# A change to a kernel

A Trainium2 kernel in raw Bass. Each change is traced through the code before it is run; then its result is given, and at the end why.

## The inputs

From the reference program:

~~~python
kernel_name = 'mk_xattn_ffn_d2_seqx_r4_1ce000'
~~~

The reference program's inputs, by name, type and shape:

~~~text
x: float32 [16, 128, 256]
ctx_1024: float32 [16, 128, 256]
L0_xattn_igate_kernel: float32 [768, 4]
L0_xattn_igate_bias: float32 [4]
L0_xattn_fgate_kernel: float32 [768, 4]
L0_xattn_fgate_bias: float32 [4]
L0_xattn_outnorm_scale: float32 [256]
L0_ffn_w_gate: float32 [768, 256]
L0_ffn_w_up: float32 [768, 256]
L0_ffn_w_down: float32 [256, 768]
L1_xattn_w_q: float32 [256, 256]
L1_xattn_b_q: float32 [256]
L1_xattn_w_k: float32 [256, 256]
L1_xattn_b_k: float32 [256]
L1_xattn_w_v: float32 [256, 256]
L1_xattn_b_v: float32 [256]
L1_xattn_w_o: float32 [256, 256]
L1_xattn_b_o: float32 [256]
L1_ffn_w_router: float32 [256, 8]
L1_ffn_wi: float32 [8, 256, 1024]
L1_ffn_wo: float32 [8, 1024, 256]
~~~

## The kernel

This version passes the check below. Parts that the changes do not touch are left out, as marked.

~~~python
from contextlib import ExitStack
import numpy as np
import concourse.bass as bass
from concourse import mybir
F32 = mybir.dt.float32
BF16 = mybir.dt.bfloat16
I32 = mybir.dt.int32
U32 = mybir.dt.uint32
I16 = mybir.dt.int16
U16 = mybir.dt.uint16
ALU = mybir.AluOpType
ACT = mybir.ActivationFunctionType
AX = mybir.AxisListType
P = 128
# ... lines 15 to 31 left out
    last = first + 2 * turns if turns else first
# ... lines 33 to 59 left out
def build(nc, A, out):
    x_d = A["x"].rearrange("b s d -> s b d")
    ctx_d = A["ctx_1024"].rearrange("b s d -> s b d")
    NB, S, D = A["x"].shape
    KD = D // P
# ... lines 65 to 81 left out
    with ctx:
# ... lines 83 to 103 left out
        bq = sb("bq", [P, KD])
# ... lines 105 to 111 left out
        XC4 = [F3[:, o:o + 1024].rearrange("p (k n) -> p k n", k=KD) for o in (512, 2048)]
        wT = [sb("wTq", [P, KD, D])[:, :, :], F3[:, 2048:2560].rearrange("p (k d) -> p k d", k=KD),
# ... lines 114 to 118 left out
        XIT = sb("XIT", [P, KD * NB * S])
# ... lines 120 to 159 left out
        XITv = XIT[:, :].rearrange("p (k n) -> p k n", k=KD)
# ... lines 161 to 183 left out
        s3 = sb("s3", [P, NB * NH0])
        var = sb("var", [P, NB * NH0])
        lnv = sb("lnv", [P, NB * NH0])
        yv = sb("yv", [P, NB * NH0])
        GA = view(HALF + 4096 + 4608 + 2048, NB, 2 * NH0)
        AG = sb("AG", [P, NB, 2 * NH0])
        lf = view(11248, NB, NH0)
        az = view(11312, NB, NH0)
        ez = view(11376, NB, NH0)
        Acol = view(11440, NB, NH0)
        aT = view(10864, P)[0:NB * NH0]
        mT = view(10992, P)[0:NB * NH0]
        zT = view(11120, P)[0:NB * NH0]
        nm = sb("nm", [P, NB, NH0])
        nmx = view(11504, NB, NH0)
        den = sb("den", [P, 2, NB * NH0])
        am = sb("am", [P, 2, 24])
        gm = sb("gm", [P, 2])
        gr = sb("gr", [2, 2])
        gd = sb("gd", [2, 2])
        sc = sb("sc", [P, 32])
        wam, wsc, winv = (view(10432 + 144 * n, 3, 48) for n in range(3))
        rm = sb("rm", [P, 2, NH1])
        rs = sb("rs", [P, 2, NH1])
        LG = XR[:, :, D:]
        r1 = sb("r1", [P, NB])
        gcol = sb("gcol", [P, 2, 3])
        token = sb("token", [P, NE, 3], U32)
        OHs = XIT[:, 0:128].bitcast(BF16)
        cum = XIT[:, 128:256].bitcast(BF16)
        tmp = XIT[:, 256:512].rearrange("p (g e k t) -> p g e k t", g=NG, e=NE, k=TOPK)
        OH = OHs.rearrange("p (g e k t) -> p k g t e", g=NG, e=NE, k=TOPK)
        q1 = XIT[:, 1280:1408].rearrange("p (b e) -> p b e", b=NB)
        rank8 = XIT[:, 1408:1536].rearrange("p (b e) -> p b e", b=NB)
        place = XIT[:, 1536:1664].rearrange("p (g e t) -> p g e t", g=NG, e=NE)
        segm = XIT[:, 1792:2048]
        LW = XIT[:, 2240:2368].rearrange("p (b e) -> p b e", b=NB)
        cidx_f = XIT[:, 2592:2592 + NG * SELW].rearrange("p (g c) -> p g c", g=NG)
        digits = XIT[:, 3072:3456].bitcast(BF16).rearrange("p (u c) -> p u c", u=2)
        ids_f = XIT[:, 2560:2560 + 2 * NB].rearrange("p (b c) -> p b c", b=NB)
        pA = ctx.enter_context(nc.psum_tensor("pA", [P, 4, 512], F32))
        pB = ctx.enter_context(nc.psum_tensor("pB", [P, 2, 512], F32))
        pC = ctx.enter_context(nc.psum_tensor("pC", [P, 2, 512], F32))
        ps = [pA[:, i, :] for i in range(4)] + [pB[:, i, :] for i in range(2)] + [pC[:, i, :] for i in range(2)]
        S_ = {}
        class Sems:
            def __getitem__(self, name):
                if name not in S_:
                    S_[name] = sem(name)
                return S_[name]
        s = Sems()
        block = ctx.enter_context(nc.Block())
        def chain(eng, name):
            count = [0]
            def link(ins):
                count[0] += 1
                ins.then_inc(s[name], 1)
                eng.wait_ge(s[name], count[0])
            return link
        XQ = 4
        W_ORDER = (10, 11, 0, 1, 2, 3, 4, 5, 6, 7, 8, 9, 12)
        WB = 3 * 48 // NB
        W1 = NB - 4
        LATE = range(2, 10)
        GATE_DVE = (0, 1, 2, 4, 5, 8, 11, 12)
        ORDER = (0, 1, 10, 2, 3, 4, 11, 12, 13, 14, 5, 6, 15, 7, 8, 9)
        OWN = (0, 1, 11, 15)
        def W_b(b):
            return WN[:, :, :].rearrange("p m (k c) -> p (m k) c", c=BLK)[:, cols(b, WB), :]
        def S_b(t, b):
            return t[:, :, :].rearrange("p m k -> p (m k)")[:, cols(b, WB)]
        def pair(p, r):
            return (T, Cu)[p % 2][:, r, :]
# ... lines 257 to 263 stand in the diff
        @block.sync
        def _(sp):
            def bcast(dst, src):
                sp.dma_start(dst, src.partition_broadcast(P)).then_inc(s["small_in"], 16)
            def late(dst, src):
                sp.dma_start(dst, src.partition_broadcast(P)).then_inc(s["late_in"], 16)
            def quarter(dst, src, q, name):
                sp.dma_start(dst[:, 4 * q:4 * q + 4, :], src[:, 4 * q:4 * q + 4, :]).then_inc(s[name], 16)
            for q in range(XQ):
                quarter(X, x_d, q, f"x_in{q}")
            gk = wgate
            sp.dma_start(gk[:, :, 0:NH0], A["L0_xattn_igate_kernel"].rearrange("(k p) h -> p k h", p=P)).then_inc(s["small_in"], 16)
            sp.dma_start(gk[:, :, NH0:2 * NH0], A["L0_xattn_fgate_kernel"].rearrange("(k p) h -> p k h", p=P)).then_inc(s["small_in"], 16)
            bcast(gb[:, 0:NH0], A["L0_xattn_igate_bias"])
            bcast(gb[:, NH0:], A["L0_xattn_fgate_bias"])
            quarter(CX, ctx_d, 0, "c_in0")
            quarter(CX, ctx_d, 1, "c_in1")
            quarter(CX, ctx_d, 2, "c_in2")
            quarter(CX, ctx_d, 3, "c_in3")
            sp.dma_start(WN[:, 0, :].rearrange("p (t d) -> p t d", t=FT), A["L0_ffn_w_up"].rearrange("(t p) d -> p t d", p=P)).then_inc(s["wbig_in"], 16)
            sp.dma_start(WN[:, 1, :].rearrange("p (t d) -> p t d", t=FT), A["L0_ffn_w_gate"].rearrange("(t p) d -> p t d", p=P)).then_inc(s["wbig_in"], 16)
            sp.dma_start(WN[:, 2, :].rearrange("p (t d) -> p t d", t=KD), A["L0_ffn_w_down"].rearrange("(t p) d -> p t d", p=P)).then_inc(s["wbig_in"], 16)
            late(oscale[:, :], A["L0_xattn_outnorm_scale"])
            late(bv[:, :], A["L1_xattn_b_v"])
            late(bo[:, :], A["L1_xattn_b_o"])
            sp.dma_start(bk[:, :], A["L1_xattn_b_k"].rearrange("(k p) -> p k", p=P), allow_slow_non_contiguous=True).then_inc(s["late_in"], 16)
            sp.dma_start(bq[:, :], A["L1_xattn_b_q"].rearrange("(k p) -> p k", p=P), allow_slow_non_contiguous=True).then_inc(s["late_in"], 16)
            sp.dma_start(wrt[:, :, :], A["L1_ffn_w_router"].rearrange("(k p) e -> p k e", p=P)).then_inc(s["late_in"], 16)
            for k in range(KD):
                for e in range(2):
                    sp.dma_start(LN[:, 3, k, :].rearrange("p (j e x) -> p j e x", j=4, e=2)[:, :, e],
                                 A["L1_xattn_w_o"].rearrange("(k p) (e j x) -> k p e j x", p=P, e=2, j=4)[k, :, e]).then_inc(s["wo_in"], 16)
            for n, nme in ((1, "k"), (2, "v"), (0, "q")):
                sp.dma_start(LN[:, n], A[f"L1_xattn_w_{nme}"].rearrange("(k p) d -> p k d", p=P)).then_inc(s[f"w{nme}_in"], 16)
            def weights_in(e, u, h):
                if isinstance(e, int) and e < 2:
                    sp.wait_ge(s["u_again"], len(LATE))
                free_after(sp, s["h_done"], e, NFT)
                sp.dma_start(WI[:, u], A["L1_ffn_wi"][bass.ds(e, 1)].squeeze(0).rearrange("(k p) f -> p k f", p=P)).then_inc(s[f"wi_in{u}"], 16)
            def weights_out(e, u, h):
                free_after(sp, s["ec_done"], e, 3)
                sp.dma_start(WO[:, u], A["L1_ffn_wo"][bass.ds(e, 1)].squeeze(0).rearrange("(k p) f -> p k f", p=P)).then_inc(s[f"wo_in{u}"], 16)
            weights_in(0, 0, 0)
            weights_out(0, 0, 0)
            weights_in(1, 1, 0)
            weights_out(1, 1, 0)
            for q in range(XQ):
                sp.wait_ge(s["x3_ready"], 4 * q + 4)
                sp.dma_start(out.rearrange("b s d -> s b d")[:, 4 * q:4 * q + 4, :], X[:, 4 * q:4 * q + 4, :]).then_inc(s["x3_out"], 16)
            xr = xr_d.rearrange("(b p) d -> p b d", p=P)
            for q in range(XQ):
                if q == 1:
                    sp.wait_ge(s["xr_act"], 4)
                else:
                    sp.wait_ge(s["xr_ready"], (2, 0, 4, 6)[q])
                sp.dma_start(xr[:, 4 * q:4 * q + 4, 0:D], XR[:, 4 * q:4 * q + 4, 0:D]).then_inc(s["xr_out"], 16)
            sp.wait_ge(s["probs"], 1)
            sp.dma_start(xr[:, :, D:], LG[:, :, :]).then_inc(s["xr_out"], 16)
            def both(e, u, h):
                if isinstance(e, int) and e < 2:
                    return
                weights_in(e, u, h)
                weights_out(e, u, h)
            steps(sp, NE, [(both, 0)])
            sp.wait_ge(s["rows_out"], 16 * 3 * NE)
            sp.wait_ge(s["x3_out"], 16 * XQ)
        @block.gpsimd
        def _(pool):
            link = chain(pool, "pool_chain")
            nc.gpsimd.memset(ones[:, :], 1.0)
            nc.gpsimd.memset(onesb[:, :], 1.0)
            nc.gpsimd.memset(ids[:, :], 0.0)
            nc.gpsimd.memset(zT[:, :], 0.0)
# ... lines 337 to 433 left out
        def _(act):
            link = chain(act, "act_chain")
            def rsqrt(k, n, lo=0):
                act.wait_ge(s["ln_var"], k + 1)
                link(nc.scalar.activation(lnv[:, lo:lo + n], var[:, lo:lo + n], ACT.Ln))
                nc.scalar.activation(yv[:, lo:lo + n], lnv[:, lo:lo + n], ACT.Exp, scale=-0.5).then_inc(s["ln_y"], 1)
            nc.scalar.preload_act_table_set("natural_log_exp_and_others")
            rsqrt(0, NB)
            def xt_keep(p):
                act.wait_ge(s["tx_done"], p + 1)
                nc.scalar.activation(XITv[:, :, 2 * p * P:(2 * p + 2) * P], ps[p % 2][:, :].rearrange("p (k n) -> p k n", k=KD), ACT.Copy, scale=0.125).then_inc(s["xt_ready"], 1)
# ... lines 445 to 454 left out
            link(nc.scalar.activation(ez[:, :, :], az[:, :, :], ACT.Exp, scale=-1.0))
            nc.scalar.activation(ez[:, :, :], ez[:, :, :], ACT.Ln, bias=1.0).then_inc(s["fgate_act"], 1)
            act.wait_ge(s["fgate_dve"], 5)
            nc.scalar.activation(nm[:, :, :], nmx[:, :, :], ACT.Exp, scale=-1.0).then_inc(s["fgate_act"], 1)
            def decay(b, u, h):
                act.wait_ge(s["mb_done"], b + 1)
                free_after(act, s["c_ready"], b)
                for n in range(NH0):
                    last = nc.scalar.activation(HD[:, u, 2 * (n % 2) + n // 2, :], ps[2 + u][:, n * P:(n + 1) * P], ACT.Exp,
                                                bias=AG[:, b, NH0 + n:NH0 + n + 1], scale=-1.0)
# ... lines 465 to 475 left out
            for i in range(2):
                n = W_ORDER[i]
                act.wait_ge(s["wtr_done"], i + 1)
                nc.scalar.activation(wT[n - 9], ps[2 + i % 2][:, :].rearrange("p (k c) -> p k c", k=2), ACT.Copy).then_inc(s["wtr_copied"], 1)
            rsqrt(1, NB * NH0)
            act.wait_ge(s["head_stat"], 1)
            def head_norm(b, u, h):
                for n in range(NH0 - 1):
                    last = nc.scalar.activation(at(HU, b)[:, n, 0:DH0], at(HU, b)[:, n, 0:DH0], ACT.Identity, scale=rstd[:, cols(b * NH0 + n, 1)], bias=s2[:, cols(b * NH0 + n, 1)])
                last.then_inc(s["h_normed"], 1)
            def keys(c):
                act.wait_ge(s["v_done"], 2 * c + 2)
                for e in range(KD):
                    nc.scalar.activation(KT[:, e, 512 * c:512 * c + 512], (pA, pB)[c % 2][:, e, :], ACT.Identity, bias=bk[:, e:e + 1]).then_inc(s["k_kept"], 1)
            def weights_copy(i):
# ... lines 491 to 494 left out
                else:
                    dst = wT[n - 9]
# ... lines 497 to 508 left out
            def copy_x(b):
                act.wait_ge(s["tr3_done"], b + 1)
                nc.scalar.activation(XITv[:, :, b * P:(b + 1) * P], ps[b % 2][:, 0:2 * P].rearrange("p (k n) -> p k n", k=2), ACT.Copy).then_inc(s["xit_ready"], 1)
# ... lines 512 to 526 left out
            def g_to_int(b):
                if b >= 4:
                    act.wait_ge(s["gs_done"], b - 3)
                nc.scalar.activation(GI[:, b % 4], F_b(G, b), ACT.Copy, scale=sc[:, 7:8]).then_inc(s["g_int_act"], 1)
            def sigmoid(b):
# ... lines 532 to 538 left out
                nc.scalar.activation(SG[:, b % 2], GI[:, b % 4], ACT.Sigmoid, scale=sc[:, 5:6]).then_inc(s["sig"], 1)
            def sig_round(b):
# ... lines 541 to 543 left out
                nc.scalar.activation(SI[:, b % 2], SG[:, b % 2], ACT.Copy, scale=65536.0).then_inc(s["sig_int"], 1)
# ... lines 545 to 561 left out
            def up_int(i, b, u):
                if i >= 3:
                    act.wait_ge(s["prod"], i - 2)
                nc.scalar.activation(UI_3[u], F_b(U, b), ACT.Abs if b in LATE else ACT.Copy, scale=sc[:, 27:28]).then_inc(s["u_int"], 1)
            def g2_int(i, b, u):
                if i >= 3:
                    act.wait_ge(s["prod"], i - 2)
                nc.scalar.activation(G2_3[u], F_b(G, b), ACT.Abs if b in LATE else ACT.Copy, scale=sc[:, 26:27]).then_inc(s["g2_int"], 1)
            for i, b in enumerate(ORDER):
                if b not in OWN:
                    up_int(i, b, i % 3)
                g2_int(i, b, i % 3)
            def again(n, u):
                act.wait_ge(s["prod"], NB)
                if n >= 2:
                    act.wait_ge(s["prod_again"], n - 1)
                nc.scalar.activation(G2[:, u], F_b(G, LATE[n]), ACT.Copy, scale=sc[:, 26:27])
                nc.scalar.activation(UI[:, u], F_b(U, LATE[n]), ACT.Copy, scale=sc[:, 27:28]).then_inc(s["u_again"], 1)
            def o_late(n):
                act.wait_ge(s["prod_again"], n + 1)
                if n >= 1:
                    act.wait_ge(s["oi_ready"], LATE[n])
                nc.scalar.activation(OI[:, :, :], F_b(U, LATE[n]), ACT.Copy, scale=sc[:, 13:14]).then_inc(s["o_int"], 1)
            again(0, 0)
            again(1, 1)
            act.wait_ge(s["sc_out"], 1)
            for n in range(len(LATE)):
                o_late(n)
                if n + 2 < len(LATE):
                    again(n + 2, n % 2)
            def xt_copy(p):
                act.wait_ge(s["c_tr"], p + 1)
                c = p // 2
                if c >= 2:
                    act.wait_ge(s["c_q"], 2 * c - 2)
                nc.scalar.activation(XC4[c % 2][:, :, (p % 2) * 2 * P:(p % 2 + 1) * 2 * P], ps[TURN_BANK[p]][:, :].rearrange("p (k n) -> p k n", k=KD), ACT.Copy).then_inc(s["c_xt"], 1)
            def q_out(c, e):
                act.wait_ge(s["c_q"], 2 * c + e + 1)
                nc.scalar.activation(XITv[:, e, 512 * c:512 * c + 512], ps[QUERY_BANK[c][e]][:, :], ACT.Identity, scale=0.25, bias=bq[:, e:e + 1]).then_inc(s["qt_ready"], 1)
            rsqrt(3, 8)
            xt_copy(0)
            xt_copy(1)
            rsqrt(4, 4, 8)
            xt_copy(2)
            q_out(0, 0)
            q_out(0, 1)
            xt_copy(3)
            def exps(b, u, e):
                act.wait_ge(s["s_sub"], 2 * b + e + 1)
                part = PR[:, u, e * NH1 // 2:(e + 1) * NH1 // 2, :]
                nc.scalar.activation(part, part, ACT.Exp).then_inc(s["p_ready"], 1)
            def os_copy(b, u):
                act.wait_ge(s["pv_done"], b + 1)
                free_after(act, s["o_tr"], b)
                nc.scalar.activation(OS[:, u], ps[5 if b < NB - 1 else 0][:, :].rearrange("p (t n) -> p t n", t=4), ACT.Copy).then_inc(s["os_ready"], 1)
            def pt_copy(b, u, g):
                if g == 0:
                    free_after(act, s["pv_done"], b)
                act.wait_ge(s["pt_tr"], b * 4 + g + 1)
                bank = pC[:, BANK_OF[g], :] if b < NB - 1 else ps[g][:, :]
                nc.scalar.activation(PT[:, u, 4 * g:4 * g + 4, :], bank.rearrange("p (k n) -> p k n", k=4), ACT.Copy).then_inc(s["pt_ready"], 1)
            def at_copy(b, u):
                act.wait_ge(s["a_tr"], b + 1)
                free_after(act, s["o_done"], b)
                nc.scalar.activation(AT[:, u], ps[OUT_BANK[b]][:, 0:2 * P].rearrange("p (k n) -> p k n", k=2), ACT.Copy).then_inc(s["at_ready"], 1)
            def xt4(p):
                act.wait_ge(s["d_tr"], p + 1)
                nc.scalar.activation(KT[:, :, 2 * p * P:(2 * p + 2) * P], ps[1 + p % 2][:, :].rearrange("p (k n) -> p k n", k=KD), ACT.Copy).then_inc(s["d_xt"], 1)
            def norm4_act(b):
                nc.scalar.activation(XR[:, b, 0:D], at(X, b), ACT.Identity, scale=rstd[:, b:b + 1], bias=s2[:, b:b + 1]).then_inc(s["xr_act"], 1)
            def lt_copy():
                act.wait_ge(s["d_lg"], 1)
                nc.scalar.activation(XCT[:, 0].rearrange("p k n -> p (k n)"), ps[3][:, :], ACT.Copy).then_inc(s["d_lt"], 1)
# ... lines 635 to 640 stand in the diff
            q_out(1, 1)
# ... lines 642 to 647 stand in the diff
                    q_out(2, 1)
                if 0 <= y < NB:
                    pt_copy(y, y % 2, 0)
                if t == 1:
                    q_out(2, 0)
                if t == 2:
                    xt_copy(6)
                if t == 4:
# ... lines 656 to 663 stand in the diff
                if x < NB:
                    exps(x, x % 2, 0)
                if 0 <= y < NB:
# ... lines 667 to 674 stand in the diff
            pt_copy(NB - 1, u, 1)
            pt_copy(NB - 1, u, 2)
            pt_copy(NB - 1, u, 3)
            os_copy(NB - 2, 1 - u)
            at_copy(NB - 3, u)
            os_copy(NB - 1, u)
            act.wait_ge(s["xr_ready"], 1)
            norm4_act(4)
            norm4_act(5)
            at_copy(NB - 2, 1 - u)
            at_copy(NB - 1, u)
            norm4_act(6)
            norm4_act(7)
            xt4(0)
            xt4(1)
            xt4(2)
            xt4(3)
            rsqrt(7, 4, 12)
            xt4(4)
            xt4(5)
            lt_copy()
            lt4_copy()
            xt4(6)
            xt4(7)
            act.wait_ge(s["lg_sub"], 1)
            nc.scalar.activation(LG[:, :, :], LG[:, :, :], ACT.Exp).then_inc(s["lg_exp"], 1)
            def select_act(b):
                far = XCT[:, 1, 1:4, :].rearrange("p k n -> p (k n)").bitcast(BF16).rearrange("p (b c) -> p b c", b=NB - SEL_DVE)[:, b - SEL_DVE]
                link(nc.scalar.activation(far, cidx[:, b // TG, :], ACT.Abs, scale=-1.0, bias=place[:, b // TG, 0, b % TG:b % TG + 1]))
                nc.scalar.activation(SEL[:, 0, b, :], far, ACT.Relu, scale=-1.0, bias=1.0).then_inc(s["sel_act"], 1)
            act.wait_ge(s["place_ready"], 1)
            for b in range(SEL_DVE, NB):
                select_act(b)
            def xet(e, u, h):
                if isinstance(e, int) and e == 0:
                    act.wait_ge(s["xe_first_tr"], 1)
                    nc.scalar.activation(XET[:, 0, :, 0:2 * P], ps[0][:, :].rearrange("p (k n) -> p k n", k=KD), ACT.Copy)
                    act.wait_ge(s["xe_tr"], 1)
                    nc.scalar.activation(XET[:, 0, :, 2 * P:ROWS], ps[4][:, 0:KD * SHORT].rearrange("p (k n) -> p k n", k=KD), ACT.Copy).then_inc(s["xet_ready"], 1)
                    return
                act.wait_ge(s["xe_tr"], e + 1)
                free_after(act, s["h_done"], e, NFT)
                for k in range(KD):
                    last = nc.scalar.activation(XET[:, u, k, :], ps[k][:, 0:ROWS], ACT.Copy)
                last.then_inc(s["xet_ready"], 1)
            def relu(e, u, h):
                free_after(act, s["ec_done"], e, 3)
                for f in range(NFT):
                    act.wait_ge(s["h_done"], e * NFT + f + 1)
                    nc.scalar.activation(HT[:, u, f, :], ps[2 + f % 2][:, 0:ROWS], ACT.Relu).then_inc(s["h_relu"], 1)
            steps(act, NE, [(xet, 0), (relu, 0)])
        @block.vector
        def _(dve):
            link = chain(dve, "dve_chain")
            V_ = nc.vector
            def variances(n, N, factor=None, lo=0):
                r = slice(lo, lo + n)
                st = ST[:, r, :]
                m0, m1, v0, v1 = (st[:, :, c] for c in (1, 4, 2, 5))
                V_.tensor_tensor(s1[:, r], m0, m1, ALU.add)
                V_.tensor_tensor(s3[:, r], v0, v1, ALU.add)
                link(V_.tensor_tensor(s2[:, r], m0, m1, ALU.subtract))
                V_.tensor_scalar(mean[:, r], s1[:, r], 0.5, None, ALU.mult)
                V_.tensor_scalar(s3[:, r], s3[:, r], 1.0 / N, EPS if factor is None else 0.0, ALU.mult, ALU.add)
                link(V_.scalar_tensor_tensor(out=lnv[:, r], in0=s2[:, r], scalar=0.25, in1=s2[:, r], op0=ALU.mult, op1=ALU.mult))
                if factor is None:
                    V_.tensor_tensor(var[:, r], s3[:, r], lnv[:, r], ALU.add).then_inc(s["ln_var"], 1)
                else:
                    link(V_.tensor_tensor(s1[:, r], s3[:, r], lnv[:, r], ALU.add))
                    link(V_.tensor_tensor(s1[:, r], s1[:, r], factor, ALU.mult))
                    link(V_.tensor_tensor(s1[:, r], s1[:, r], factor, ALU.mult))
                    V_.tensor_scalar(var[:, r], s1[:, r], EPS, None, ALU.add).then_inc(s["ln_var"], 1)
# ... lines 747 to 916 left out
            def x_int(c):
                part = XITv[:, :, cols(c, 512)]
# ... lines 919 to 1036 left out
            V_.tensor_scalar(bq[:, :], bq[:, :], 0.25, None, ALU.mult)
# ... lines 1038 to 1062 left out
            def add_attn(b):
                dve.wait_ge(s["o_done"], b + 1)
                dve.wait_ge(s["bo_added"], b + 1)
                V_.tensor_tensor(at(X, b), ps[OUT_BANK[b]][:, 2 * P:4 * P], at(X, b), ALU.add).then_inc(s["x3_ready"], 1)
            def stats4(b):
                dve.wait_ge(s["x3_ready"], b + 1)
                V_.bn_stats(at(ST, b), at(X, b)).then_inc(s["row_stats"], 1)
            def attn_out(b, u):
# ... lines 1071 to 1073 left out
                free_after(dve, s["a_tr"], b)
# ... lines 1075 to 1220 left out
        def _(pe):
            mm, tr = nc.tensor.matmul, nc.tensor.transpose
            def keep_busy(bank, n):
                for _ in range(n):
                    mm(bank[:, 0:P], ident[:, :], ident[:, :], start=True, stop=True)
# ... lines 1226 to 1243 left out
            def gates(c):
# ... lines 1245 to 1250 left out
                for k in range(4):
                    last = mm(ps[4 + c % 2][32 * k:32 * k + 32, :], wgate[:, k, :], (XITv[:, k] if k < KD else KT[:, k - KD])[:, 512 * c:512 * c + 512], start=True, stop=True)
# ... lines 1253 to 1273 left out
            mm(ps[7][:, 256:256 + NB * NH0], tri[:, :], lf[:, :, :].rearrange("p b h -> p (b h)"), start=True, stop=True).then_inc(s["fgate_pe"], 1)
# ... lines 1275 to 1278 left out
            def spread_max(b, u, h):
# ... lines 1280 to 1283 left out
                for n in range(NH0):
                    mm(ps[2 + u][:, n * P:(n + 1) * P], AG[:, b, n:n + 1].broadcast_to([P, P]), ident[:, :], is_transpose=True, start=(n == 0), stop=False)
                mm(ps[2 + u][:, :].rearrange("p (h n) -> p h n", h=NH0), ident_b[:, :], late_b[:, :].unsqueeze(1).broadcast_to([P, NH0, P]),
                   start=False, stop=True).then_inc(s["mb_done"], 1)
            def scores0(b, u, h):
                if b >= 2:
                    pe.wait_ge(s["c_ready"], b - 1)
                for n in range(NH0):
                    r = DH0 * (n % 2)
                    last = mm((pB, pA)[u][:, n % 2, (n // 2) * P:(n // 2 + 1) * P], KT[r:r + DH0, n // 2, b * P:(b + 1) * P], XITv[r:r + DH0, n // 2, b * P:(b + 1) * P], start=True, stop=True)
                last.then_inc(s["qk_done"], 1)
            def values0(b, u, h):
# ... lines 1296 to 1300 left out
                for n in range(NH0):
                    last = mm(pC[:, u, n * w:n * w + P], HC[:, u, 2 * (n % 2) + n // 2, :], VUf[:, b * VUW + n * w:b * VUW + n * w + P], start=True, stop=True)
# ... lines 1303 to 1331 left out
            def keys_values(c):
                if c >= 2:
                    pe.wait_ge(s["k_kept"], 2 * (c - 1))
                for e in range(KD):
                    for k in range(KD):
                        mm((pA, pB)[c % 2][:, e, :], wT[1][:, k, e * P:(e + 1) * P], KT[:, k, 512 * c:512 * c + 512], start=(k == 0), stop=(k == KD - 1))
                for i in range(2):
                    if c >= 1:
                        pe.wait_ge(s["v_kept"], 2 * (c - 1) + i + 1)
                    for r in range(2):
                        b = 4 * c + 2 * i + r
                        for k in range(KD):
                            last = mm(pC[:, i, r * D:(r + 1) * D], KT[:, k, b * P:(b + 1) * P], wT[2][:, k, :], start=(k == 0), stop=(k == KD - 1))
# ... lines 1345 to 1358 left out
                    last = tr(ps[b % 2][:, k * P:(k + 1) * P], XL[:, b, k * P:(k + 1) * P], ident[:, :])
                last.then_inc(s["tr3_done"], 1)
            for b in range(NB):
                turn3(b)
                if b % 3 != 2:
                    weights_turn(2 + b - b // 3)
            def max_turn(k, n):
                pe.wait_ge(s["gm_ready"], k + 1)
                tr(ps[5 if k == 3 else 0][0:n, 0:P], gm[:, 0:n], ident[:, :]).then_inc(s["gmT"], 1)
            def max_spread(k, n):
                pe.wait_ge(s["gr_ready"], k + 1)
                mm(ps[5 if k == 3 else 0][:, 256:256 + n], ones[0:n, :], gd[0:n, 0:n], start=True, stop=True).then_inc(s["gm_all"], 1)
            def whole_max(k, n):
                max_turn(k, n)
                max_spread(k, n)
            pe.wait_ge(s["wtr_copied"], 13)
            pe.wait_ge(s["k_kept"], 8)
            pe.wait_ge(s["v_kept"], 8)
            pe.wait_ge(s["xit_ready"], NB)
            whole_max(0, 1)
            keep_busy(ps[1], 8)
            def product(w, name, c, f):
                for k in range(KD):
                    last = mm(ps[2 + f][:, :], w[:, k, f * P:(f + 1) * P], XITv[:, k, cols(c, 512)], start=(k == 0), stop=(k == KD - 1))
                last.then_inc(s[f"{name}_done"], 1)
            def gate_chunk(c):
                pe.wait_ge(s["xi_ready"], c + 1)
                for f in range(FT):
                    if not (isinstance(c, int) and c == 0):
                        pe.wait_ge(s["gate_out"], (c - 1) * FT + f + 1)
                    product(wgtT, "gate", c, f)
            gate_chunk(0)
            with pe.Fori(1, 3) as c:
                gate_chunk(c)
            gate_chunk(3)
            def up_half(n, k):
                c, f = n // FT, n % FT
                if k == 0 and n < FT:
                    pe.wait_ge(s["gate_out"], 3 * FT + n + 1)
                elif k == 0:
                    pe.wait_ge(s["up_out"], n - FT + 1)
                return mm(ps[2 + f][:, :], wupT[:, k, f * P:(f + 1) * P], XITv[:, k, cols(c, 512)], start=(k == 0), stop=(k == KD - 1))
            up_half(0, 0)
            up_half(0, 1).then_inc(s["up_done"], 1)
            max_turn(1, 1)
            up_half(1, 0)
            max_spread(1, 1)
            up_half(1, 1).then_inc(s["up_done"], 1)
            for n in range(2, 4 * FT):
                up_half(n, 0)
                up_half(n, 1).then_inc(s["up_done"], 1)
            whole_max(2, 2)
            pe.wait_ge(s["up_out"], 4 * FT)
            pe.wait_ge(s["prod"], NB - 3)
            keep_busy(ps[4], 7)
            whole_max(3, 1)
            keep_busy(ps[4], 6)
            def down(b, u):
                pe.wait_ge(s["oi_ready"], b + 1)
                free_after(pe, s["x2_ready"], b)
                for f in range(FT):
                    last = mm(ps[6 + u][:, 0:D], OT[:, u, f, :], wdnT[:, f, :], start=(f == 0), stop=(f == FT - 1))
                last.then_inc(s["down_done"], 1)
            def c_turn(p):
                pe.wait_ge(s["xn3"], 2 * p + 2)
                if 2 <= p < 6:
                    pe.wait_ge(s["c_xt"], p - 1)
                for k in range(KD):
                    for r in range(2):
                        last = tr(ps[TURN_BANK[p]][:, (2 * k + r) * P:(2 * k + r + 1) * P], pair(p, r)[:, k * P:(k + 1) * P], ident[:, :])
                last.then_inc(s["c_tr"], 1)
            def c_query(c, e):
                pe.wait_ge(s["c_xt"], 2 * c + 2)
# ... lines 1432 to 1437 stand in the diff
                    c_turn(b - 11)
                if b == 13:
# ... lines 1440 to 1446 stand in the diff
                for e in range(2):
                    for j in range(4):
                        last = mm(ps[j][:, 2 * e * P:(2 * e + 2) * P], XITv[32 * j:32 * j + 32, e, b * P:(b + 1) * P],
                                  KM[32 * j:32 * j + 32, u, e, :, :].rearrange("p r n -> p (r n)"), start=True, stop=True)
                last.then_inc(s["scores"], 1)
            def turn_group(b, u, g, bank):
                for n in range(4):
                    last = tr(bank[:, n * P:(n + 1) * P], PR[:, u, 4 * g + n, :], ident[:, :])
                last.then_inc(s["pt_tr"], 1)
            def value_group(b, u, g):
                pe.wait_ge(s["pt_ready"], 4 * b + g + 1)
                bank = ps[5 if b < NB - 1 else 0]
                for n in range(4):
                    head = 8 * (n // 2) + 2 * g + n % 2
                    o = b * VW + head * (DH1 + 1)
                    last = mm(bank[32 * n:32 * n + 32, g * P:(g + 1) * P], Vf[:, o:o + 32], PT[:, u, 4 * g + n, :], start=True, stop=True)
                return last
            def last_turn(g):
                if g % 2 == 0:
                    pe.wait_ge(s["p_ready"], 2 * NB - 1 + g // 2)
                turn_group(NB - 1, (NB - 1) % 2, g, ps[g])
            def turn_0(b, u):
                pe.wait_ge(s["p_ready"], 2 * b + 1)
                if b == 0:
                    pe.wait_ge(s["qt_ready"], 4)
                elif b == 1:
                    pe.wait_ge(s["pt_ready"], 2)
                else:
                    pe.wait_ge(s["ao_ready"], b - 1)
                turn_group(b, u, 0, pC[:, BANK_OF[0], :])
            def turn_1(b, u):
                pe.wait_ge(s["pt_ready"], 4 * b + 1)
                turn_group(b, u, 1, pC[:, BANK_OF[1], :])
            def turn_2(b, u):
                pe.wait_ge(s["p_ready"], 2 * b + 2)
                if b >= 1:
# ... lines 1483 to 1490 stand in the diff
                turn_group(b, u, 3, pC[:, BANK_OF[3], :])
            def values(b, u):
                if 1 <= b < NB - 1:
                    pe.wait_ge(s["os_ready"], b)
                else:
                    pe.wait_ge(s["c_xt"], 6)
                for g in range(4):
                    last = value_group(b, u, g)
                last.then_inc(s["pv_done"], 1)
            def o_turn(b, u):
                pe.wait_ge(s["os_ready"], b + 1)
                if b + 2 < NB:
                    pe.wait_ge(s["pt_ready"], 4 * (b + 1) + 2)
                else:
                    pe.wait_ge(s["ao_ready"], NB - 2)
                for t in range(4):
                    last = tr(pC[:, 1 if b < NB - 1 else 0, t * P:(t + 1) * P], OS[:, u, t, :], ident[:, :])
                last.then_inc(s["o_tr"], 1)
            def a_turn(b, u):
                pe.wait_ge(s["ao_ready"], b + 1)
                if 1 <= b < NB - 2:
# ... lines 1512 to 1519 stand in the diff
            def a_out(b, u):
                pe.wait_ge(s["at_ready"], b + 1)
                for k in range(KD):
                    last = mm(ps[OUT_BANK[b]][:, 2 * P:4 * P], AT[:, u, k, :], wT[3][:, k, :], start=(k == 0), stop=(k == KD - 1))
                last.then_inc(s["o_done"], 1)
            def d_turn(p):
                if p in (2, 3):
                    pe.wait_ge(s["xr_act"], 2 * p - 2)
                else:
                    pe.wait_ge(s["xr_ready"], p + 1 if p < 2 else p - 1)
                if p >= 2:
                    pe.wait_ge(s["d_xt"], p - 1)
                else:
                    pe.wait_ge(s["pt_ready"], 4 * NB)
                for k in range(KD):
                    for r in range(2):
                        last = tr(ps[1 + p % 2][:, (2 * k + r) * P:(2 * k + r + 1) * P], XR[:, 2 * p + r, k * P:(k + 1) * P], ident[:, :])
                last.then_inc(s["d_tr"], 1)
            def d_logits():
                pe.wait_ge(s["d_xt"], 4)
                pe.wait_ge(s["x3_ready"], NB - 1)
                for c in range(2):
                    for k in range(KD):
                        last = mm(ps[3][32 * (2 * c + k):32 * (2 * c + k) + 32, :], wrt_f[:, k * NE:k * NE + 32],
                                  KT[:, k, 512 * c:512 * c + 512], start=True, stop=True)
                last.then_inc(s["d_lg"], 1)
            def d_logits4():
                pe.wait_ge(s["d_xt"], 6)
                pe.wait_ge(s["ao_ready"], NB - 1)
                for k in range(KD):
                    for r in range(4):
                        last = mm(ps[7][32 * r:32 * r + 32, 0:P], wrt_f[:, k * NE:k * NE + 32], KT[:, k, (8 + r) * P:(9 + r) * P], start=(k == 0), stop=(k == KD - 1))
                last.then_inc(s["d_lg"], 1)
            def d_back4():
                pe.wait_ge(s["d_lt"], 2)
                tr(ps[7][:, P:2 * P], XCT[:, 1, 0, :], ident[:, :]).then_inc(s["d_bk"], 1)
            def d_back():
                pe.wait_ge(s["d_lt"], 1)
                for r in range(4):
                    last = tr(ps[4][:, r * P:(r + 1) * P], XCT[:, 0, r, :], ident[:, :])
                last.then_inc(s["d_bk"], 1)
            def d_row(b):
                pe.wait_ge(s["d_xt"], b // 2 + 1)
                if b == 12:
                    pe.wait_ge(s["ao_ready"], NB)
                o = (b % 4) * NE
                for k in range(KD):
                    last = mm(ps[6][:, o:o + NE], KT[:, k, b * P:(b + 1) * P], wrt[:, k, :], start=(k == 0), stop=(k == KD - 1))
                last.then_inc(s["d_row"], 1)
            c_turn(4)
            scores1(0, 0)
            c_turn(5)
            pe.wait_ge(s["x2_ready"], NB)
            c_query(1, 0)
            c_query(1, 1)
            c_query(2, 0)
            for t in range(NB - 1):
                x, y, o, a = t, t - 1, t - 2, t - 3
                if t == 1:
                    pe.wait_ge(s["qt_ready"], 5)
                    c_query(2, 1)
                if 0 <= a < NB:
                    a_out(a, a % 2)
                if 0 <= o < NB:
                    o_turn(o, o % 2)
                if 0 <= y < NB:
                    turn_3(y, y % 2)
                if x + 1 < NB:
# ... lines 1588 to 1598 stand in the diff
                    pe.wait_ge(s["pt_ready"], 4)
                    c_turn(6)
                if t == 3:
                    pe.wait_ge(s["pt_ready"], 12)
                    c_turn(7)
                if 0 <= y < NB:
                    values(y, y % 2)
                if x < NB:
                    turn_1(x, x % 2)
                    turn_2(x, x % 2)
            u = (NB - 1) % 2
            a_out(NB - 4, 1 - u)
            o_turn(NB - 3, u)
            turn_3(NB - 2, 1 - u)
            last_turn(0)
            last_turn(1)
            values(NB - 2, 1 - u)
            last_turn(2)
            last_turn(3)
            a_turn(NB - 3, u)
            values(NB - 1, u)
            o_turn(NB - 2, 1 - u)
            a_out(NB - 3, u)
            o_turn(NB - 1, u)
            a_turn(NB - 2, 1 - u)
            d_turn(0)
            a_turn(NB - 1, u)
            a_out(NB - 2, 1 - u)
            a_out(NB - 1, u)
            d_turn(1)
            for p in range(2, 6):
                d_turn(p)
            d_logits()
            d_logits4()
            d_turn(6)
            d_back()
            d_back4()
            d_turn(7)
            for b in range(12, NB):
                d_row(b)
            pe.wait_ge(s["oh_ready"], 1)
            mm(ps[6][:, 0:TOPK * NB * NE], stri[:, :], OHs[:, :], start=True, stop=False)
            pe.wait_ge(s["oh_ready"], 2)
            mm(ps[6][:, 0:TOPK * NB * NE], onesb[:, :], cum[:, :], start=False, stop=True).then_inc(s["cnt_done"], 1)
            def e_tokens(e):
                u = e % 2
                if e >= 1:
                    pe.wait_ge(s["token_ready"], e)
                for b in range(NB):
                    g, o = b // TG, 32 * (b % 4)
                    if b % TG == 0:
                        pe.wait_ge(s["sel_ready"], 2 * e + g + 1)
                    if e == 0 and b >= SEL_DVE:
                        pe.wait_ge(s["sel_act"], b - SEL_DVE + 1)
                    last = mm(ps[7][o:o + 32, g * SELW:(g + 1) * SELW], ids[:, 2 * b:2 * b + 32], SEL[:, u, b, :],
                              start=(b % TG < 4), stop=(b % TG >= 4))
                last.then_inc(s["id_done"], 1)
            def e_places(e):
                u, o = e % 2, NG * SELW
                pe.wait_ge(s["id_kept"], e + 1)
                for c in range(2):
                    mm(ps[7][:, o + c:o + c + 1], digits[:, u, c * SELW:c * SELW + P], pick[:, 0:1], start=True, stop=True)
                mm(ps[7][0:SHORT, o + 2:o + 3], digits[:, u, P:SELW], pick[:, 0:1], start=True, stop=False)
                mm(ps[7][0:SHORT, o + 2:o + 3], digits[:, u, SELW + P:2 * SELW], pick[:, 0:1], start=False, stop=True).then_inc(s["id_sum"], 1)
            def e_turn(e, u, h):
                if e == 0:
                    keep_busy(ps[5], 13)
                    for c in range(3):
                        pe.wait_ge(s[f"xe_first{c}" if c < 2 else "xe_in0"], 16)
                        for k in range(KD):
                            if c < 2:
                                last = tr(ps[0][:, (2 * k + c) * P:(2 * k + c + 1) * P], XE[:, 0, c, k * P:(k + 1) * P], ident[:, :])
                            else:
# ... lines 1672 to 1687 left out
            def e_hidden(e, u, h):
                pe.wait_ge(s["xet_ready"], e + 1)
                pe.wait_ge(s[f"wi_in{u}"], (h + 1) * 16)
                for f in range(NFT):
# ... lines 1692 to 1698 left out
                    for k in range(KD):
                        last = mm(ps[2 + f % 2][:, 0:ROWS], WI[:, u, k, f * P:(f + 1) * P], XET[:, u, k, :], start=(k == 0), stop=(k == KD - 1))
                    last.then_inc(s["h_done"], 1)
            def e_out(e, u, h):
# ... lines 1703 to 1705 left out
                for f in range(NFT):
                    pe.wait_ge(s["h_relu"], e * NFT + f + 1)
                    o = (f % 2) * SHORT
                    last = mm(ps[6][o:o + SHORT, 0:D], HT[:, u, f, 2 * P:ROWS], WO[:, u, f, :], start=(f < 2), stop=(f >= NFT - 2))
                last.then_inc(s["ec_done"], 1)
                for c in range(2):
                    if c == 1 and e + 1 < NE:
                        e_turn(e + 1, (e + 1) % 2, (e + 1) // 2)
                    for f in range(NFT):
                        last = mm(ps[4 + c][:, 0:D], HT[:, u, f, c * P:(c + 1) * P], WO[:, u, f, :], start=(f == 0), stop=(f == NFT - 1))
# ... lines 1716 to 1740 left out
~~~

## The check

Each version is built for the chip and then run in the instruction-level simulator with its race detector on. The run must end, and the outputs must be finite and agree with the reference within bounds. A version can fail by a data race, a semaphore race, a deadlock, NaN or inf, wrong values, a read of memory that it has not written, or a refusal by the build. The simulator fills memory that was never written with NaN and refuses most reads of bytes that still belong to an earlier tile.

## Change 1, to the kernel above

~~~diff
--- before.py
+++ after.py
@@ -257,7 +257,8 @@
         SEL_DVE = 12
         BANK_OF = (1, 1, 0, 0)
         OUT_BANK = [4] * (NB - 2) + [3, 5]
-        QUERY_BANK = ((2, 3), (6, 7), (4, 4), (4, 6))
+        QUERY_BANK = ((2, 3), (6, 7), (4, 4))
+        PIECE_STEP = 4
         TURN_BANK = (4, 5, 4, 5, 4, 5, 6, 6)
         def F_b(t, b):
             return t[:, :, cols(b, P)]
@@ -635,6 +636,11 @@
             def lt4_copy():
                 act.wait_ge(s["d_lg"], 2)
                 nc.scalar.activation(XCT[:, 1, 0, :], ps[7][:, 0:P], ACT.Copy).then_inc(s["d_lt"], 1)
+            def piece_out(n):
+                b, e = 12 + n // 2, n % 2
+                act.wait_ge(s["c_q"], 7 + n)
+                act.wait_ge(s["a_tr"], PIECE_STEP + n - 1)
+                nc.scalar.activation(XITv[:, e, b * P:(b + 1) * P], ps[4][:, 2 * P:3 * P], ACT.Identity, scale=0.25, bias=bq[:, e:e + 1]).then_inc(s["qt_ready"], 1)
             xt_copy(4)
             xt_copy(5)
             q_out(1, 0)
@@ -642,6 +648,8 @@
             rsqrt(5, 4, 12)
             for t in range(NB):
                 x, y, o, a = t, t - 1, t - 2, t - 3
+                if PIECE_STEP < t <= PIECE_STEP + 8:
+                    piece_out(t - PIECE_STEP - 1)
                 if a >= 0 and a < NB:
                     at_copy(a, a % 2)
                 if t == 2:
@@ -656,8 +664,6 @@
                     xt_copy(7)
                 if 0 <= o < NB:
                     os_copy(o, o % 2)
-                if t == 5:
-                    q_out(3, 1)
                 if 0 <= y < NB:
                     pt_copy(y, y % 2, 1)
                     pt_copy(y, y % 2, 2)
@@ -667,8 +673,6 @@
                     pt_copy(y, y % 2, 3)
                 if x < NB:
                     exps(x, x % 2, 1)
-                if t == 4:
-                    q_out(3, 0)
             u = (NB - 1) % 2
             rsqrt(6, 12)
             pt_copy(NB - 1, u, 0)
@@ -1432,6 +1436,13 @@
                 for k in range(KD):
                     last = mm(ps[QUERY_BANK[c][e]][:, :], wT[0][:, k, e * P:(e + 1) * P], XC4[c % 2][:, k, :], start=(k == 0), stop=(k == KD - 1))
                 last.then_inc(s["c_q"], 1)
+            def query_piece(n):
+                b, e = 12 + n // 2, n % 2
+                pe.wait_ge(s["c_xt"], 7 + n // 4)
+                pe.wait_ge(s["x3_ready"], PIECE_STEP + n - 2)
+                for k in range(KD):
+                    last = mm(ps[4][:, 2 * P:3 * P], wT[0][:, k, e * P:(e + 1) * P], XC4[1][:, k, (b - 12) * P:(b - 11) * P], start=(k == 0), stop=(k == KD - 1))
+                last.then_inc(s["c_q"], 1)
             for b in range(NB):
                 down(b, b % 2)
                 if 11 <= b < 15:
@@ -1440,7 +1451,7 @@
                     c_query(0, 0)
                     c_query(0, 1)
             def scores1(b, u):
-                pe.wait_ge(s["qt_ready"], 2 * (b // 4) + 2)
+                pe.wait_ge(s["qt_ready"], 2 * (b // 4) + 2 if b < 12 else 2 * b - 16)
                 pe.wait_ge(s["km_ready"], b + 1)
                 if b >= 1:
                     pe.wait_ge(s["s_sub"], 2 * b)
@@ -1483,8 +1494,6 @@
                     pe.wait_ge(s["pt_ready"], 4 * b)
                 if b in (1, 3):
                     pe.wait_ge(s["c_xt"], 7 if b == 1 else 8)
-                if b == 4:
-                    pe.wait_ge(s["qt_ready"], 8)
                 turn_group(b, u, 2, pC[:, BANK_OF[2], :])
             def turn_3(b, u):
                 pe.wait_ge(s["pt_ready"], 4 * b + 3)
@@ -1512,8 +1521,8 @@
                     pe.wait_ge(s["x3_ready"], b)
                 elif b == NB - 2:
                     pe.wait_ge(s["pt_ready"], 4 * NB)
-                if b in (0, 2):
-                    pe.wait_ge(s["qt_ready"], 6 if b == 0 else 7)
+                if b == 0:
+                    pe.wait_ge(s["qt_ready"], 6)
                 for k in range(KD):
                     last = tr(ps[OUT_BANK[b]][:, k * P:(k + 1) * P], AO[:, u, k * P:(k + 1) * P], ident[:, :])
                 last.then_inc(s["a_tr"], 1)
@@ -1588,11 +1597,8 @@
                     scores1(x + 1, (x + 1) % 2)
                 if x < NB:
                     turn_0(x, x % 2)
-                if t == 4:
-                    pe.wait_ge(s["x3_ready"], 2)
-                    c_query(3, 0)
-                    pe.wait_ge(s["pt_ready"], 16)
-                    c_query(3, 1)
+                if PIECE_STEP <= t < PIECE_STEP + 8:
+                    query_piece(t - PIECE_STEP)
                 if 0 <= o < NB:
                     a_turn(o, o % 2)
                 if t == 1:
~~~

### Trace

1. The diff, in order.
   - QUERY_BANK loses its entry for c=3; PIECE_STEP = 4 is added.
   - Scalar engine: piece_out(n) waits c_q >= 7+n and a_tr >= 3+n, reads ps[4][:, 256:384], writes XITv[:, e, b*P:(b+1)*P], increments qt_ready. It is called at the head of steps t=5..12. The calls q_out(3,0) at t=4 and q_out(3,1) at t=5 go.
   - Tensor engine: query_piece(n) waits c_xt >= 7+n//4 and x3_ready >= 2+n, writes ps[4][:, 256:384] from XC4[1], increments c_q. It is called at t=4..11 between turn_0 and a_turn. c_query(3,0) and c_query(3,1) go, with waits x3_ready >= 2 and pt_ready >= 16.
   - scores1 waits qt_ready >= 2b-16 for b >= 12. turn_2 loses qt_ready >= 8 at b=4. a_turn loses qt_ready >= 7 at b=2.

2. Counts of c_q. Full queries run for c=0,1,2 with two e each, so c_q is 6 before the pieces. Piece n makes 7+n, which matches piece_out. qt_ready is likewise 6 after q_out(2,1) and q_out(2,0). Piece n makes it 7+n. For b=12, scores1 needs 8, meaning pieces 0 and 1. For b=15 it needs 14, meaning pieces 0..7. The value matches 6 + 2*(b-11).

3. Do the pieces write the right columns? n=0..7 gives b=12,12,13,13,14,14,15,15 and e alternates. The source is XC4[1][:, k, 0:128] for b=12 up to 384:512 for b=15. xt_copy(p) with c=p//2=3 writes XC4[1], half p%2. Pieces 0..3 use columns 0:256 from p=6, giving c_xt >= 7. Pieces 4..7 use p=7, giving c_xt >= 8. This fits 7+n//4. Scale 0.25 and bias bq are those of q_out.

4. Can xt_copy(6) or xt_copy(7) be late? xt_copy(6) runs at step t=2 on the scalar queue and xt_copy(7) at t=4, while the tensor engine issues c_turn(6) at t=1 and c_turn(7) at t=3. Piece 0 at tensor step 4 needs c_xt >= 7 from scalar step 2. Piece 4 at tensor step 8 needs scalar step 4. xt_copy(6) and (7) overwrite XC4[1], last read by c=1 queries; their wait c_q >= 2*3-2 = 4 stands unchanged.

5. Bank 4, half 256:512, is also the output of a_out: ps[OUT_BANK[b]][:, 2*P:4*P] with OUT_BANK[b]=4 for b<14. At tensor step t the order is a_out(t-3), o_turn(t-2), turn_3(t-1), scores1(t+1), turn_0(t), query_piece(t-4), a_turn(t-2). add_attn on the vector engine reads a_out's region and increments x3_ready to b+1. Piece n at t=4+n follows a_out(t-3)=a_out(n+1), and its wait x3_ready >= n+2 says that add_attn(n+1) has completed. For n=0: a_out(1), x3_ready >= 2. For n=7, t=11: a_out(8), x3_ready >= 9. So the output is consumed before the piece overwrites it.

6. Does the piece collide with at_copy, a scalar read of ps[4][:, 0:256]? at_copy(a) waits a_tr >= a+1 and precedes a_out(a), which waits at_ready >= a+1. Before piece n, the tensor engine issued a_out(n+1), which waited at_ready >= n+2. at_copy(n+1) is thus complete, and the next a_turn is a_turn(t-2)=a_turn(n+2), issued after the piece. No reader of bank 4 is live during the piece, since at_copy(n+2) needs a_tr >= n+3.

7. Can piece_out collide with a_turn(n+2), a tensor write to bank 4 columns 0:256? piece_out waits a_tr >= PIECE_STEP+n-1 = n+3, the count after a_turn(n+2) (b=n+2 makes n+3). So it reads after that transpose completes. The next tensor write to bank 4 is a_out(n+2) at step t+1; it waits at_ready >= n+3, incremented by at_copy(n+2). On the scalar queue at step t=5+n, piece_out(n) comes first, then at_copy(a=t-3=n+2). The Trainium skill's PSUM page calls the ScalarE queue strict FIFO. With at_copy's completion following piece_out's read, a_out is ordered behind it. For n=7: scalar step 12, at_copy(9); a_out(9) at tensor step 12. This closes both the overwrite and the same-bank tensor/scalar conflict.

8. Vector reads of bank 4: add_attn(n+1) is complete before piece n (step 5). add_attn(n+2) waits o_done >= n+3, after a_out(n+2), which is after piece_out. Vector and scalar therefore do not overlap on the bank. The transposes in a_turn wait x3_ready >= b = n+2, which is met already.

9. Does the start flag of the piece damage an open group? start=(k==0) clears bits over bank 4's 2 KiB. a_turn's transposes and a_out's group are closed at that moment: a_out(n+1) finished before the piece, a_turn starts after the piece group stops. Data in 0:256 is not cleared and is already spent. a_turn's clearing after the piece leaves data in 256:384 intact. No partial sum is broken.

10. Deadlock check. Tensor step 4, piece 0: x3_ready >= 2 needs add_attn(1), which needs a_out(1), issued earlier in step 4. It was the requirement of the removed c_query(3,0) as well. For n>=1 the new demand is that add_attn(n+1) come without depending on tensor work after the piece. add_attn waits o_done and bo_added; the vector loop placing is in omitted lines. The later a_turn(n+2) itself waits x3_ready >= n+2 in the same step and directly follows the piece, with c_xt satisfied. The piece's x3 wait is therefore the same value as that of `a_turn(n+2)`; only the piece matmuls and `a_turn`'s `ao_ready` wait lie between. No new cycle arises from it.

11. Scalar side: piece_out(n) at the head of step 5+n waits a_turn(n+2), in tensor step 4+n. at_copy(n+2) immediately after waits a_tr >= n+3, the same count. c_q 7+n precedes that transpose in tensor order. No new cycle.

12. scores1(12) is issued at tensor step 11 and needs qt_ready 8: pieces 0,1, scalar steps 5,6. scores1(13) at step 12 needs 10, pieces to n=3. scores1(14) at step 13 needs 12, n=5, scalar step 10. scores1(15) at tensor step 14 needs 14, n=7, scalar step 12, which needs a_tr >= 10, a_turn(9) at tensor step 11. All are earlier. NB-1=15 tensor steps cover t=4..11.

13. Removed waits. turn_2's qt_ready >= 8 at b=4 guarded pC bank index 0 = ps[6], used by old QUERY_BANK[3][1]=6; no piece touches ps[6]. a_turn's qt_ready >= 7 at b=2 guarded bank 4 against the older query. Which query? QUERY_BANK[2]=(4,4), counts 5 and 6 for c=2. Count 7 was q_out(3,0), yet that was produced after scalar step 4, and a_turn(2) sits in tensor step 4 after c_query(3,0): it was the drain of bank 4. Its new counterpart is piece 0 in columns 256:384, which a_turn(2) does not write, and piece_out waits for it (step 7). pt_ready >= 16 guarded ps[6] for c_query(3,1) and leaves with it.

14. Is the XITv target still read? Piece_out writes XITv columns 1536:2048 for e=0,1. Earlier readers include the up/gate products, long finished before c_q. Other XIT views such as OHs, tmp, q1, rank8 and segm belong to routing; segm = XIT[:, 1792:2048] and place at 1536:1664 overlay XITv row k=0. Can vector code write these while Q lives, later now than before? The vector code's routing uses of them follow logits, after scores1(15) and the final steps. The columns ids_f 2560:2592 and cidx_f from 2592 overlay k=1, query columns 512 up, and digits 3072:3456 overlay query columns 1024:1408. Row k=1 pieces occupy 3584:4096, past digits' end at 3456. cidx_f's end depends on the unprinted SELW; its fill time is in omitted lines, and the old version read the same columns until scores1(15) too, so only writes before the piece would newly matter, and those would be overwritten in either version's lifetime.

15. Do both engines read bq properly? The vector scaling of bq precedes q_out(0,0) and piece_out uses the same operand. Query weights wT[0] are its own buffer. XC4[1] = F3[:, 2048:3072] must now stay unwritten until piece 7 at tensor step 11, whereas it was free after step 4. F3's other overlays include wT[1] at 2048:2560, written earlier, and any later tenant is not visible in printed lines: the buffers XR, PR, VU and KM have unprinted addresses. A tenant written between attention steps 4 and 11 would race. The diff touches no such line, and no printed statement writes F3 in that window.

16. Forecast: the counts, bank 4 orderings and queue orders all close. The riskiest new access is piece_out's read of ps[4][:, 256:384] beside a_turn and a_out; it is closed by a_tr >= PIECE_STEP + n - 1 and by at_copy following it on the same queue. The residual risk is the longer life of XC4[1], whose neighbours lie in omitted lines. A pass is expected.

Verdict before the run: it passes the check (chance of passing: 77 in 100).

### Result

The version passed the check.

## Why change 1 passed

A near version failed with a data race:

~~~text
PsumBankConflict: PSUM bank conflict (core 0): Activation READ(pB) and the earlier PE WRITE(pB) both use PSUM bank 4, partitions 0-31, and nothing orders them: the earlier instruction is PE instruction #942 and engine Activation is only synchronized with PE instructions through #940.
Prior Instruction I-4883 :  PE Matmult out=[dt.float32@pB_set+128:[[1024, 128], [1, 128]]] in=[dt.float32@ident_set:[[128, 128], [1, 128]], dt.float32@arena_set+10112:[[24576, 128], [1, 128]]] start_tensor_calc=True stop_tensor_calc=True is_transpose=True tile_size=(128, 128) tile_position=(0, 0)  update:S[a_tr]++1
[cut]
~~~

From that version to this one:

~~~diff
--- before.py
+++ after.py
@@ -640,4 +640,5 @@
                 b, e = 12 + n // 2, n % 2
                 act.wait_ge(s["c_q"], 7 + n)
+                act.wait_ge(s["a_tr"], PIECE_STEP + n - 1)
                 nc.scalar.activation(XITv[:, e, b * P:(b + 1) * P], ps[4][:, 2 * P:3 * P], ACT.Identity, scale=0.25, bias=bq[:, e:e + 1]).then_inc(s["qt_ready"], 1)
             xt_copy(4)
@@ -1521,6 +1522,6 @@
                 elif b == NB - 2:
                     pe.wait_ge(s["pt_ready"], 4 * NB)
-                if b in (0, 2):
-                    pe.wait_ge(s["qt_ready"], 6 if b == 0 else 7)
+                if b == 0:
+                    pe.wait_ge(s["qt_ready"], 6)
                 for k in range(KD):
                     last = tr(ps[OUT_BANK[b]][:, k * P:(k + 1) * P], AO[:, u, k * P:(k + 1) * P], ident[:, :])
~~~

Bank 4 carries both the query pieces, `ps[4][:, 2 * P:3 * P]`, and the transposes of `a_turn`, columns 0 to 255. The tensor engine issues `a_turn(n+2)` directly after `query_piece(n)`, so a wait on `c_q` alone lets the scalar read run beside those transposes. Different columns do not help: the Trainium skill's PSUM page puts a collision at bank and quadrant, and the message likewise names the bank and partitions 0-31.

The near version had only the `c_q` wait; its `a_turn` waited for `qt_ready` at 7 for b = 2, which covered piece 0 only. The message shows a transpose at `pB_set+128` that updates `a_tr`, PE #942, with Activation synchronized through #940. That fits the piece's last matmul followed by two transposes, likely piece 1 against `a_turn(3)`.

Here `act.wait_ge(s["a_tr"], PIECE_STEP + n - 1)` asks for n+3, the count after `a_turn(n+2)`, so the read starts after both transposes. The far side holds too: `a_out(n+2)` waits `at_ready` at n+3, raised by `at_copy(n+2)`, which follows `piece_out(n)` on the in-order scalar queue. The old `qt_ready` wait at 7 for b = 2 had to go with it: `a_turn(2)` would wait for `piece_out(0)`, which now waits for `a_turn(2)`, a deadlock. Before the piece, `x3_ready` at n+2 shows that `add_attn(n+1)` has finished reading the bank.

The trace in hindsight. The forecast was right, for the right cause. Step 7 decided it, with steps 5, 6 and 8 for the other users of bank 4. Step 15 is false in "no printed statement writes F3 in that window": `xt_copy(7)` runs in scalar step 4 and writes `XC4[1]`, columns 256 to 511, which lies in `F3[:, 2048:3072]`. It is harmless, since pieces 0 to 3 read columns 0 to 255 and pieces 4 to 7 wait for `c_xt` at 8. Steps 10, 14 and 15 left doubts on omitted lines: the vector loop, the extent of `cidx_f`, and later tenants of `F3`. The pass settles these for the simulator's check; the chip was not run.

To carry over. When a PSUM read is moved to run between another engine's successive writes to the same bank, count the semaphore of the write issued right after its producer, for every trip, and find what holds back the next write; disjoint columns do not separate them.
